# A change to a kernel

A Trainium2 kernel in raw Bass. Each change is traced through the code before it is run; then its result is given, and at the end why.

## The inputs

The reference program's inputs, by name, type and shape:

~~~text
x: float32 [6250, 96]
src: int32 [200000]
dst: int32 [200000]
edge_attr_96: float32 [200000, 96]
L0_gnn_W: float32 [96, 96]
L0_gnn_att_src: float32 [96]
L0_gnn_att_dst: float32 [96]
L0_gnn_bias: float32 [96]
L1_gnn_W_pre: float32 [96, 96]
L1_gnn_b_pre: float32 [96]
L1_gnn_W1: float32 [96, 96]
L1_gnn_b1: float32 [96]
L1_gnn_W2: float32 [96, 96]
L1_gnn_b2: float32 [96]
~~~

## The kernel

This version passes the check below. Parts that the changes do not touch are left out, as marked.

~~~python
from contextlib import ExitStack
import concourse.bass as bass
from concourse import mybir
FP32 = mybir.dt.float32
# ... lines 5 to 10 stand in the diff
P = 128
TILES = 8
SLOTS = 5
RING = 3
WIN = 72
SLIM = 40
SLIM_ROUNDS = 19
FAR = 2.0 ** 50
NEG = -1e30
SLOPE = 0.2
EPS = 1e-5
CB = 4
BOOKED = 5
# ... lines 24 to 29 stand in the diff
    GE = P * TILES
    GROUPS = -(-E // GE)
    ROUNDS = (GROUPS - 1) // SLOTS
    LAST = GROUPS - 1
    LAST_E = E - LAST * GE
    LAST_T = next(t for t in range(1, TILES + 1) if LAST_E % t == 0 and LAST_E // t <= P)
    assert LAST == ROUNDS * SLOTS and LAST_T == TILES // 2
# ... lines 37 to 39 left out
    CHUNKS = -(-N // CN)
    LAST_N = N - (CHUNKS - 1) * CN
    assert LAST_N <= P and CHUNKS % RING == 1
    FULL = N // P
    NP = CHUNKS * CN
    assert NP >= N + WIN
# ... lines 46 to 49 left out
    assert SLIM_G <= TG <= P and 1 < SLIM_ROUNDS < ROUNDS and EVEN < TG - 1
# ... lines 51 to 54 left out
    assert REST_B == CB == 4
    HALF = REST_B // 2
    HALVES = ((0, HALF), (HALF, REST_B))
    LAST_P = (N - FULL * P) // 16 * 16
    assert 0 < LAST_P < N - FULL * P
    STORED = 16 * (MCHUNKS + 5)
    DUE = 16
    assert MCHUNKS < DUE
    MAXW = -(-(N - 1) // SLIM)
    BITS = N.bit_length()
    ctx = ExitStack()
    with ctx:
        def sb(name, shape, dt=FP32):
            return ctx.enter_context(nc.sbuf_tensor(name, shape, dt))
        def sem(name):
            return ctx.enter_context(nc.semaphore(name))
        def sems(name, n):
# ... lines 72 to 77 stand in the diff
        acc = sb("acc", [D1, NP])
        x1 = sb("x1", [P, NP // P, D2])
        src_i = sb("src_i", [P, SLOTS, TILES], INT32)
        src_last = sb("src_last", [P, LAST_T], INT32)
        src_next = sb("src_next", [P, SLOTS, TILES], INT32)
        dst_i = sb("dst_i", [P, SLOTS, TILES], INT32)
        rows = sb("rows", [P, SLOTS, TILES * D2])
        attr = sb("attr", [P, SLOTS, TILES * D])
# ... lines 86 to 97 left out
        no_node = sb("no_node", [P, TILES], INT32)
# ... lines 99 to 126 left out
        rden = sb("rden", [P, 1, CB])
        bst = sb("bst", [P, CB, 6])
        mv = sb("mv", [P, 1, 2 * CB])
        var = sb("var", [P, 2, CB])
# ... lines 131 to 136 stand in the diff
        high = sb("high", [TG, 2])
        steps_i = sb("steps_i", [TG, 2, MAXW], INT32)
        more = sb("more", [TG, 2, MAXW])
        extra = sb("extra", [TG, 2])
# ... lines 141 to 143 left out
        win_tab = sb("win_tab", [1, 3, GROUPS + 1], INT32)
        group_no = sb("group_no", [TG, 2], INT32)
        chunk_end = sb("chunk_end", [TG, MCHUNKS], INT32)
# ... lines 147 to 149 left out
        ready = onehot[0:1, :, :].rearrange("p s n -> p (s n)")[:, 0:ROUNDS * MCHUNKS]\
            .rearrange("p (r c) -> p r c", c=MCHUNKS)
        ready_n = sb("ready_n", [1, ROUNDS + 2])
        due_tab = sb("due_tab", [1, ROUNDS + 1], INT32)
# ... lines 154 to 157 left out
        assert max(b - a for a, b in zip(PIECE, PIECE[1:])) <= PART and ERA % HOTS == 0 and HC >= BOOKED * P
        key_i = sb("key_i", [P, NB], INT32)
# ... lines 160 to 164 left out
        assert at_got + BOOKED * D <= 2 * NP
        h32 = node[:, 0:at_tab].rearrange("p (a d) -> p a d", d=D)
        tab = node[:, at_tab:at_src].bitcast(BF16).rearrange("p (a k d) -> p a k d", k=3, d=D)
        src_all = node[:, at_src:at_src16].bitcast(INT32)
        src16 = node[:, at_src16:at_got].bitcast(INT16).rearrange("p (r e) -> p r e", r=3)
        got = node[:, at_got:at_got + BOOKED * D].rearrange("p (u d) -> p u d", d=D)
        pair = ctx.enter_context(nc.psum_tensor("pair", [P, 2, 512], FP32))
# ... lines 172 to 174 left out
        assert AT_SCORE < CHUNKS - 1
        parts = [(0, 1), (1, 2), (2, 4), (4, 6), (6, 8), (8, CHUNKS - 1)]
        s_x = sems("s_x", len(parts) + 1)
        s_w0 = sem("s_w0")
        s_last = sem("s_last")
        s_w = sem("s_w")
        s_dsts = sem("s_dsts")
        s_const = sem("s_const")
# ... lines 183 to 185 left out
        s_line = sem("s_line")
        s_begun = sem("s_begun")
        s_since = sem("s_since")
        s_tab0 = sem("s_tab0")
# ... lines 190 to 225 left out
        class Edge:
            def __init__(self, n):
                self.src = sems(f"e{n}_src", SLOTS)
                self.dst = sems(f"e{n}_dst", SLOTS)
                self.attr = sems(f"e{n}_attr", SLOTS)
                self.rows = sems(f"e{n}_rows", SLOTS)
# ... lines 232 to 261 left out
        e0, e1 = Edge(0), Edge(1)
        t0, tx = Top("t0"), Top("tx")
        x0_acc, x1_acc = sem("x0_acc"), sem("x1_acc")
        x0_v, x1_v = sem("x0_v"), sem("x1_v")
        e0_far = sem("e0_far")
        e0_part = sem("e0_part")
# ... lines 268 to 273 stand in the diff
        def p_slope(w, n=TILES):
            return pair[:, 0:n // (TILES // 2), 0:TILES // 2 * w].rearrange("p h (j n) -> p h j n", n=w)
        p_node, p_node2 = bank[6], bank[7]
        p_half, p_half2, p_half3 = (bank[6], bank[7]), (bank[5], bank[2]), (bank[0], bank[1])
        p_line = bank[7][0:1, 0:2 * GROUPS]
# ... lines 279 to 282 left out
        p_attr = pair.rearrange("p h n -> p (h n)")[:, 0:TILES * D]
        p_dst1 = pair.rearrange("p h n -> p (h n)")[:, TILES * D:TILES * D + TILES]
        assert SLOTS <= 5 and MN + WIN <= 512
        def place0(u, it):
            return rows_next[:, u, :] if second(it) else rows[:, u, :]
        def rows0(u, it):
            return place0(u, it).rearrange("p (j d) -> p j d", j=TILES)
        def rows1(u):
            return rows[:, u, 0:TILES * D].rearrange("p (j d) -> p j d", j=TILES)
        def tiles_of(g):
            return LAST_T if g is LAST else TILES
# ... lines 294 to 305 left out
        def first(it):
            return isinstance(it, int) and it == 0
        def second(it):
            return isinstance(it, int) and it == 1
        def x_here(eng, c):
            for i, (a, b) in enumerate(parts):
                if a <= c < b:
                    eng.wait_ge(s_x[i], 16)
            if c == CHUNKS - 1:
                eng.wait_ge(s_x[-1], 16)
        def groups(eng, body, after_round=None, alone=0):
            def one(it, w, then):
                for u in range(SLOTS):
                    body(it * SLOTS + u, it, u, (w,) * (SLOTS - u) + (then,) * (u + 1))
                if after_round:
                    after_round(it)
            for it in range(alone):
                one(it, SLIM, SLIM)
            with eng.Fori(alone, SLIM_ROUNDS - 1) as it:
                one(it, SLIM, SLIM)
            one(SLIM_ROUNDS - 1, SLIM, WIN)
            with eng.Fori(SLIM_ROUNDS, ROUNDS - 1) as it:
                one(it, WIN, WIN)
            one(ROUNDS - 1, WIN, WIN)
            return body(LAST, ROUNDS, 0, (WIN,))
        def named(it, u, ws):
            return f"{u}_{ws[0]}_{isinstance(it, int)}_{it is ROUNDS}_{first(it)}_{second(it)}"
        due_regs = {}
        def due_chunks(eng, k):
            return eng.value_load(due_tab[0:1, bass.ds(k, 1)], min_val=0, max_val=(MCHUNKS + 1) * DUE)
        def due(eng, k, body, packed=None):
            if packed is None:
                packed = due_chunks(eng, k)
            with eng.If((packed & (DUE - 1)) > 0):
                if eng not in due_regs:
                    due_regs[eng] = eng.alloc_register("due"), eng.alloc_register("chunk")
                n_reg, chunk_reg = due_regs[eng]
                eng.reg_alu(n_reg, packed, DUE - 1, ALU.bitwise_and)
                eng.reg_alu(chunk_reg, packed, DUE.bit_length() - 1, ALU.logical_shift_right)
                with eng.Fori(0, eng.snap(n_reg, min_val=0, max_val=MCHUNKS)):
                    body(eng.snap(chunk_reg, min_val=0, max_val=MCHUNKS - 1))
                    eng.reg_add(chunk_reg, chunk_reg, 1)
        def rest(eng, body, last, packed=None):
            due(eng, ROUNDS, body, packed)
            last(MCHUNKS)
        def cols(half):
            return slice(half[0] * P, half[1] * P)
        def nodes(c, blocks):
            return bass.ds(c * MN, blocks * P)
        def every_chunk(*stages):
            for t in range(-max(lead for lead, _ in stages), CHUNKS):
                for lead, body in stages:
                    c = t + lead
                    if 0 <= c < CHUNKS:
                        body(c, c % RING, c // RING)
        def gathered(g, it):
# ... lines 362 to 374 stand in the diff
        def fetching(it):
            return it is not ROUNDS and it is not ROUNDS - 1
        MARKED = ((0, 1), (2, 3), (4,), (5, 6), (7,))
        FETCHED = ((0, 1), (2, 3), (4,), (5,), (6, 7))
        def piece(c):
            return slice(PIECE[c], PIECE[c + 1])
        class Steps:
            def __init__(self, eng, s, base, most):
                self.eng, self.s, self.base, self.n, self.most = eng, s, base, 0, most
            def step(self, ins):
                self.n += 1
                assert self.n <= self.most
                ins.then_inc(self.s, 1)
            def wait(self, n=None):
                self.eng.wait_ge(self.s, self.base + (n or self.n))
# ... lines 390 to 392 left out
            def done(self):
                assert self.n == self.most
        block = ctx.enter_context(nc.Block())
        @block.sync
        def _(sp):
            def indices(to, of, u, landed):
                sp.dma_start(to[:, u, :], of[u * GE:(u + 1) * GE].rearrange("(p j) -> p j", j=TILES)).then_inc(landed, 16)
            indices(src_i, src, 0, e0.src[0])
            sp.dma_start(w0x[0:D, 0:D], w0).then_inc(s_w0, 16)
            sp.dma_start(att[:, 0:1], att_src.rearrange("(d a) -> d a", a=1)).then_inc(s_w0, 16)
            sp.dma_start(att[:, 1:2], att_dst.rearrange("(d a) -> d a", a=1)).then_inc(s_w0, 16)
            for i, (a, b) in enumerate(parts[:-1]):
                if i == 3:
                    for u in range(1, SLOTS):
                        indices(src_i, src, u, e0.src[u])
                sp.dma_start(x1[:, a * CB:b * CB, 0:D], x[a * CN:b * CN, :].rearrange("(b p) d -> p b d", p=P))\
                    .then_inc(s_x[i], 16)
            sp.wait_ge(s_fill, 1)
            sp.dma_start(x1[0:LAST_N, (CHUNKS - 1) * CB, 0:D], x[(CHUNKS - 1) * CN:N, :]).then_inc(s_x[-1], 16)
            for u in range(SLOTS):
                indices(dst_i, dst, u, e0.dst[u])
            for u in range(SLOTS):
                sp.wait_ge(e0.src[u], 16)
                sp.dma_start(src_next[:, u, :],
                             src[(SLOTS + u) * GE:(SLOTS + u + 1) * GE].rearrange("(p j) -> p j", j=TILES))\
                    .then_inc(e0.src[u], 16)
# ... lines 419 to 422 left out
            sp.dma_start(b1s[:, :], b1.rearrange("(d a) -> d a", a=1)).then_inc(s_w, 16)
            sp.dma_start(b2s[:, :], b2.rearrange("(d a) -> d a", a=1)).then_inc(s_w, 16)
            sp.dma_start(w0x[D:D1, 0:D], bias0.rearrange("(a d) -> a d", a=1)).then_inc(s_w, 16)
            sp.wait_ge(s_fill, 2)
# ... lines 427 to 432 stand in the diff
                    sp.dma_start(table0[bass.ds(c * CN, CN), :].rearrange("(b p) d -> p b d", p=P),
                                 x1[:, bass.ds(c * CB, CB), :]).then_inc(a_st, 16)
                sp.wait_ge(a_row, CHUNKS)
                sp.dma_start(table0[(CHUNKS - 1) * CN:N, :], x1[0:LAST_N, (CHUNKS - 1) * CB, :]).then_inc(a_st, 16)
            def load_edges(e, attrs):
                def body(g, it, u, ws):
                    n, t = (LAST_E, LAST_T) if g is LAST else (GE, TILES)
                    m = n // t
                    sp.wait_ge(e.free, g + 1)
                    if first(it) and not attrs:
                        return
                    if g is LAST:
                        sp.dma_start(dst_i[:, u, :], no_node[:, :]).then_inc(e.pad, 16)
                        sp.wait_ge(e.pad, 16)
                    elif attrs or not second(it):
                        sp.dma_start(src_i[0:m, u, 0:t], src[bass.ds(g * GE, n)].rearrange("(p j) -> p j", j=t))\
                            .then_inc(e.src[u], 16)
                    sp.dma_start(dst_i[0:m, u, 0:t], dst[bass.ds(g * GE, n)].rearrange("(p j) -> p j", j=t))\
                        .then_inc(e.dst[u], 16)
                    if attrs:
                        sp.dma_start(attr[0:m, u, 0:t * D],
# ... lines 454 to 473 stand in the diff
                    at = ((it + (it is not ROUNDS - 1)) * SLOTS + k) * GE + P * (TILES - 1)
                    sp.dma_start(src_all[:, k * P:(k + 1) * P],
                                 src[bass.ds(at, P)].rearrange("(p e) -> p e", p=1).broadcast_to([P, P]))\
                        .then_inc(g_src, 16)
# ... lines 478 to 480 left out
            def store_end(dram, stored):
                for a, b in ((0, LAST_P), (LAST_P, N - FULL * P)):
                    sp.dma_start(dram[FULL * P + a:FULL * P + b, :], by_block(rowt[:, 0, :])[a:b, REST_B - 1, :])\
                        .then_inc(stored, 16)
            def load_table(c):
# ... lines 486 to 488 left out
                sp.dma_start(h32[:, a:full, :], table1[a * P:full * P, :].rearrange("(a p) d -> p a d", p=P))\
                    .then_inc(landed, 16)
                if full < b:
                    sp.dma_start(h32[0:N - FULL * P, FULL, :], table1[FULL * P:N, :]).then_inc(landed, 16)
# ... lines 493 to 503 stand in the diff
                    sp.wait_ge(m_g, MCHUNKS + 2)
                    store_end(table1, m_st)
                    load_booked_src(it)
                if first(it) and u == SLOTS - 1:
                    sp.wait_ge(h_zero, 1)
                    sp.wait_ge(m_st, STORED)
                    for c in range(ERA):
                        load_table(c)
# ... lines 512 to 518 stand in the diff
            store_end(out, f_st)
        @block.gpsimd
        def _(pool):
            pool.memset(ident[:, :], 0.0).then_inc(s_const, 1)
            pool.wait_ge(s_const, 1)
            pool.affine_select(out=ident[:, :], in_=ident[:, :], compare_op=ALU.not_equal, fill=1.0,
                               base=0, pattern=[[-1, P]], channel_multiplier=1).then_inc(s_const, 1)
            pool.iota(group_no[:, :], pattern=[[SLIM_G, 2]], base=1, channel_multiplier=1)
            pool.iota(chunk_end[:, :], pattern=[[MN, MCHUNKS]], base=MN, channel_multiplier=0)
            pool.iota(steps_i[:, 0, :], pattern=[[SLIM, MAXW]], base=SLIM, channel_multiplier=0)
            pool.iota(steps_i[:, 1, :], pattern=[[WIN, MAXW]], base=WIN, channel_multiplier=0).then_inc(s_const, 1)
            pool.iota(key_i[:, :], pattern=[[P, NB]], base=0, channel_multiplier=1)
            pool.iota(iota[:, 0:CN], pattern=[[1, CN]], base=0, channel_multiplier=0).then_inc(s_const, 1)
            pool.wait_ge(s_const, 4)
# ... lines 533 to 539 stand in the diff
                                                    bass.IndirectOffsetOnAxis(ap=src_last[:, j:j + 1], axis=0))\
                                .then_inc(e.rows[u], 16)
                        return
                    pool.wait_ge(e.src[u], 16 * (it + 1))
                    pool.sem_inc(g_go, 1)
                    if e is e0 and first(it):
                        for j in range(TILES):
                            pool.indirect_dma_start(rows0(u, it)[:, j, 0:D], None, x,
                                                    bass.IndirectOffsetOnAxis(ap=src_i[:, u, j:j + 1], axis=0))\
                                .then_inc(e.rows[u], 16)
# ... lines 550 to 553 left out
                    if e is e0 and second(it):
                        pool.wait_ge(e.rows[u], 16 * TILES)
                        for j in range(TILES):
                            pool.indirect_dma_start(rows_next[:, u, j * width:(j + 1) * width], None, table,
# ... lines 558 to 564 stand in the diff
                return body
            groups(pool, gather(e0, table0, D2), alone=2)
            pool.wait_ge(m_st, STORED)
            groups(pool, gather(e1, table1, D), alone=1)
        @block.scalar
        def _(act):
            for k, n in ((0, TG), (1, TG - 1)):
                for a, b in ((0, EVEN), (EVEN, n)):
                    act.dma_start(dsts[a:b, k, :],
                                  dst[(k * SLIM_G + a) * GE:(k * SLIM_G + b) * GE].rearrange("(p e) -> p e", e=GE))\
                        .then_inc(s_dsts, 16)
            tail = E - LAST * GE
            rep = 64
            assert (GE - tail) % rep == 0 and tail >= rep
            act.dma_start(dsts[TG - 1:TG, 1, 0:tail], dst[LAST * GE:E].rearrange("(p e) -> p e", p=1))\
                .then_inc(s_dsts, 16)
            act.dma_start(dsts[TG - 1:TG, 1, tail:GE].rearrange("p (a b) -> p a b", b=rep),
                          dst[E - rep:E].rearrange("(p a b) -> p a b", p=1, a=1)
                          .broadcast_to([1, (GE - tail) // rep, rep])).then_inc(s_dsts, 16)
            a, b = parts[-1]
            act.dma_start(x1[:, a * CB:b * CB, 0:D], x[a * CN:b * CN, :].rearrange("(b p) d -> p b d", p=P))\
                .then_inc(s_x[len(parts) - 1], 16)
            act.wait_ge(s_const, 4)
            for c in range(1, CHUNKS):
                last = act.activation(iota[:, columns(c)], iota[:, 0:CN], ACT.Copy, bias=float(c * CN))
            last.then_inc(s_const, 1)
            def turned(c, u, r):
                act.wait_ge(a_t, c + 1)
                act.activation(acc[0:D, columns(c)], bank[6][0:D, :], ACT.Copy).then_inc(a_tc, 1)
            def columns0(c, u, r):
                act.wait_ge(a_col, c + 1)
                act.activation(adst[:, columns(c)], bank[u][:, :], ACT.Copy)
# ... lines 597 to 602 stand in the diff
                act.reg_alu(act_lo[u], first, (1 << BITS) - 1, ALU.bitwise_and)
                lo = act.snap(act_lo[u], min_val=0, max_val=N - 1)
                act.wait_ge(e0.dst[u], 16 * (it + 1))
                act.activation(far_dst[:, u, :], dst_i[:, u, :], ACT.Copy, scale=-FAR).then_inc(e0_far, 1)
                act.wait_ge(e0_far, g + 1)
                for j in range(tiles_of(g)):
                    last = act.activation(wide(onehot[:, u, :], w)[:, j, :], iota[:, bass.ds(lo, w)], ACT.Square,
                                          scale=FAR, bias=far_dst[:, u, j:j + 1])
                last.then_inc(t0.away, 1)
            def given(g, it, u, w):
                lo = act.snap(act_lo[u], min_val=0, max_val=N - 1)
                act.wait_ge(t0.shift, g + 1)
                act.activation(p_dst[:, 0:w], adst[:, bass.ds(lo, w)], ACT.Copy)
                if first(it):
                    act.wait_ge(e0_score, g + 1)
                else:
                    act.wait_ge(e0.rows[u], gathered(g, it))
                act.activation(p_src, rows0(u, it)[:, :, D1], ACT.Copy).then_inc(t0.given, 1)
            def weights(g, it, u, ws):
                w = ws[0]
                if g is not LAST and u > 0:
                    away(g + 1, it + (u + 1) // SLOTS, (u + 1) % SLOTS, ws[1])
                act.wait_ge(t0.shift, g + 2)
                act.activation(p_slope(w, tiles_of(g)), by_half(score[:, :], w, tiles_of(g)), ACT.Copy, scale=SLOPE).then_inc(t0.slope, 1)
                act.wait_ge(t0.newp, g + 1)
                act.activation(p_newp[:, 0:w], newp[:, 0:w], ACT.Copy).then_inc(t0.newpb, 1)
                if g is not LAST:
# ... lines 630 to 635 left out
                act.activation(onehot[:, u, 0:tiles_of(g) * w], score[:, 0:tiles_of(g) * w], ACT.Exp).then_inc(t0.w, 1)
                further = act.value_load(win_tab[0:1, 1, bass.ds(g, 1)], min_val=0, max_val=MAXW)
                with act.If(further > 0):
                    before = act.value_load(win_tab[0:1, 2, bass.ds(g, 1)], min_val=0, max_val=GROUPS * MAXW)
# ... lines 640 to 643 left out
                if u == SLOTS - 1 and it is not ROUNDS - 1:
                    away(g + 2, it + 1, 1, ws[2])
            act.wait_ge(s_const, 5)
# ... lines 647 to 649 left out
            def middle(c, blocks=MB):
                table_for(ACT.Tanh, 0)
                act.wait_ge(m_rden, c + 1)
                for b in range(blocks):
                    last = act.activation(rowu[:, 0, b * D:(b + 1) * D], p_node[:, b * D1:b * D1 + D], ACT.Tanh,
                                          scale=rden[:, 0, b:b + 1])
# ... lines 656 to 660 left out
                act.activation(x1[:, bass.ds(c * MB, blocks), 0:D], by_block(xs[:, 0, :])[:, 0:blocks, :], ACT.Copy)
                act.wait_ge(m_x1t, c + 1)
                act.activation(colw[0:D, 0, 0:blocks * P], p_node2[0:D, 0:blocks * P], ACT.Copy).then_inc(m_colw, 1)
                act.wait_ge(m_colw, c + 1)
                act.activation(acc[0:D, nodes(c, blocks)], colw[0:D, 0, 0:blocks * P], ACT.Copy).then_inc(m_acc, 1)
# ... lines 666 to 670 left out
                store(table1, c, m_st)
# ... lines 672 to 677 left out
            def middle_last(c):
                table_for(ACT.Tanh, 0)
                for k, (a, b) in enumerate(HALVES):
                    act.wait_ge(m_rden, c + 1 + k)
                    for i in range(a, b):
                        last = act.activation(rowu[:, 0, i * D:(i + 1) * D],
                                              p_half[k][:, (i - a) * D1:(i - a) * D1 + D], ACT.Tanh,
                                              scale=rden[:, 0, i:i + 1])
# ... lines 686 to 689 left out
                for k, (a, b) in enumerate(HALVES):
                    act.wait_ge(m_x1t, c + 1 + k)
                    act.activation(colw[0:D, 0, cols((a, b))], p_half[k][0:D, 0:HALF * P], ACT.Copy).then_inc(m_colw, 1)
                table_for(ACT.Gelu, 2)
                for k, (a, b) in enumerate(HALVES):
# ... lines 695 to 699 left out
                store_third(table1, m_st)
                act.wait_ge(m_colw, c + 2)
                act.activation(acc[0:D, nodes(c, REST_B)], colw[0:D, 0, 0:REST_B * P], ACT.Copy).then_inc(m_acc, 1)
                act.activation(x1[:, bass.ds(c * MB, REST_B), 0:D], by_block(xs[:, 0, :]), ACT.Copy)
            act.sem_inc(t0.w, 1)
            act.sem_inc(m_st, 16)
            act.sem_inc(f_st, 16)
            act.sem_inc(t0.shift, 1)
# ... lines 708 to 714 left out
            groups(act, weights, middle_due, alone=2)
# ... lines 716 to 730 left out
            def final_last(c):
                table_for(ACT.Gelu, 2)
                for k, (a, b) in enumerate(HALVES):
# ... lines 734 to 736 left out
                for k, (a, b) in enumerate(HALVES):
# ... lines 738 to 746 left out
            def feed(g, it, u):
                act.wait_ge(e1_msg, g + 1)
                act.wait_ge(e1.dst[u], loaded1(it, u))
                act.activation(p_dst1, dst_i[:, u, :], ACT.Copy)
                act.wait_ge(e1.attr[u], loaded1(it, u))
                act.activation(p_attr, attr[:, u, :], ACT.Copy).then_inc(e1_fed, 1)
            def shorten_src(it):
                act.wait_ge(g_src, 16 * BOOKED * (it + 1))
                if not first(it):
                    act.wait_ge(g_hot, it * ERA)
                act.activation(src16[:, :, 0:ROW3], src_all.rearrange("p (r e) -> p r e", r=3), ACT.Copy)\
                    .then_inc(g_src16, 1)
            def ahead(g, it, u, ws):
                if first(it):
                    if u == 0:
                        shorten_src(it)
                    for c in MARKED[u]:
                        act.wait_ge(h_in[min(c, ERA - 2)], 16 if c < ERA - 2 else 48)
                        act.activation(tab[:, piece(c), 0, :], h32[:, piece(c), :], ACT.Copy).then_inc(h_hi, 1)
                        act.wait_ge(h_rest, c + 1)
# ... lines 767 to 772 stand in the diff
                    shorten_src(it + 1)
            act.sem_inc(e1_msg, 1)
            act.sem_inc(g_src16, 1)
            act.wait_ge(h_zero, 1)
            feed(0, 0, 0)
            groups(act, ahead, final_due, alone=1)
# ... lines 779 to 781 left out
        def _(pe):
            pe.wait_ge(s_w0, 16 * 3)
            pe.wait_ge(s_const, 2)
# ... lines 785 to 803 left out
            def lines(c, u, r):
                if c == AT_LINES:
                    pe.wait_ge(s_tab0, 1)
                    for k, n in enumerate(TAB_G):
# ... lines 808 to 811 left out
                    pe.transpose(p_begun, begun[:, :, :].rearrange("p c k -> p (c k)"), ident[0:TG, 0:TG])\
                        .then_inc(s_line, 1)
                if c == AT_WINDOWS + 1:
                    pe.wait_ge(s_begun, 1)
# ... lines 816 to 831 left out
            def attend(g, it, u, ws):
                w = ws[0]
                further = pe.value_load(win_tab[0:1, 1, bass.ds(g, 1)], min_val=0, max_val=MAXW)
                with pe.If(further > 0):
                    before = pe.value_load(win_tab[0:1, 2, bass.ds(g, 1)], min_val=0, max_val=GROUPS * MAXW)
# ... lines 837 to 843 left out
                if g is LAST:
# ... lines 845 to 868 left out
            groups(pe, attend, alone=2)
            def unread(n):
                for _ in range(n):
                    pe.matmul(bank[0][:, 0:P], ident[:, :], ones[:, 0:P], start=True, stop=True)
            def middle_last(c):
                for k, (a, b) in enumerate(HALVES):
# ... lines 875 to 880 left out
                for k, (a, b) in enumerate(HALVES):
# ... lines 882 to 886 left out
                for k, (a, b) in enumerate(HALVES):
# ... lines 888 to 894 left out
            pe.matmul(p_acc1, zeros[:, 0:D], zeros[:, 0:WIN], start=True, stop=True).then_inc(e1.acc, 1)
# ... lines 896 to 900 left out
            def fetch(it, c):
                pe.wait_ge(g_hot, it * ERA + c + 1)
                if first(it):
# ... lines 904 to 906 left out
                for i, a in enumerate(range(PIECE[c], PIECE[c + 1])):
                    for t in range(BOOKED):
# ... lines 909 to 923 left out
            def gather_sum(g, it, u, ws):
                w = ws[0]
                if g is LAST:
                    unread(10)
                elif it is ROUNDS - 1 and u == SLOTS - 1:
                    pe.wait_ge(g_out, (ROUNDS - 1) * 2 + 1)
                    unread(12)
                pe.wait_ge(e1_hot, g + 1)
                pe.wait_ge(e1_msg, g + 2)
                pe.wait_ge(e1.free, g + SLOTS)
                window1(p_acc1, onehot[:, u, :], u, e1.acc, w, tiles_of(g))
                further = pe.value_load(win_tab[0:1, 1, bass.ds(g, 1)], min_val=0, max_val=MAXW)
# ... lines 936 to 947 left out
            pe.wait_ge(e1.free, GROUPS + SLOTS)
# ... lines 949 to 966 left out
        def _(v):
            v.sem_inc(e0.free, SLOTS - 1)
            v.sem_inc(e1.free, SLOTS - 1)
            v.sem_inc(a_peak, RING)
            v.memset(x1[:, N // P:NP // P, 0:D], 0.0).then_inc(s_fill, 1)
# ... lines 972 to 984 left out
            v.wait_ge(s_w0, 16 * 3)
# ... lines 986 to 996 left out
            def rows_made(c, u, r):
                x_here(v, c)
                chunk = x1[:, bass.ds(c * CB, CB), :]
                v.tensor_tensor(by_block(rowu[:, u, :]), chunk[:, :, 0:D],
                                w0src[:, None, :].broadcast_to([P, CB, D]), ALU.mult).then_inc(a_v, 1)
# ... lines 1002 to 1004 left out
            def score_column(u):
                v.wait_ge(e0.rows[u], 16 * TILES)
# ... lines 1007 to 1010 left out
            def spans():
                v.wait_ge(s_dsts, 16 * 6)
                v.wait_ge(s_const, 3)
# ... lines 1014 to 1025 left out
                v.tensor_reduce(extra[:, :], more[:, :, :], AX.X, ALU.add).then_inc(s_tab0, 1)
# ... lines 1027 to 1032 left out
            def windows_made():
                v.wait_ge(s_line, 1)
                v.tensor_reduce(begun_col[:, :], p_begun, AX.X, ALU.max)
                v.tensor_copy(line[:, :, :].rearrange("p a g -> p (a g)"), p_line).then_inc(s_begun, 1)
                v.wait_ge(s_begun, 1)
                v.tensor_copy(win_tab[:, 1, 0:GROUPS], line[:, 1, :])
                v.scalar_tensor_tensor(win_tab[:, 0, 0:GROUPS], line[:, 1, :], float(1 << BITS), line[:, 0, :], ALU.mult, ALU.add)
                v.tensor_tensor_scan(upto[:, :], run[:, :], line[:, 1, :], 0.0, ALU.mult, ALU.add).then_inc(s_v, 1)
                v.wait_ge(s_v, 5)
                v.tensor_tensor(win_tab[:, 2, 0:GROUPS], upto[:, :], line[:, 1, :], ALU.subtract).then_inc(s_tab, 1)
            def due_made():
                v.wait_ge(s_since, 1)
                v.wait_ge(s_const, 5)
# ... lines 1046 to 1053 left out
                v.tensor_reduce(ready_n[:, 1:ROUNDS + 1], ready[:, :, :], AX.X, ALU.add).then_inc(s_v, 1)
                v.wait_ge(s_v, 8)
                v.scalar_tensor_tensor(due_tab[:, :], ready_n[:, 0:ROUNDS + 1], DUE - 1.0, ready_n[:, 1:ROUNDS + 2],
                                       ALU.mult, ALU.add).then_inc(s_tab, 1)
# ... lines 1058 to 1111 left out
            def attend(g, it, u, ws):
# ... lines 1113 to 1136 left out
                st.link(v.tensor_tensor(acc[:, before_here], acc[:, before_here], fade[:, (u - 1) % SLOTS, 0:w], ALU.mult))
# ... lines 1138 to 1144 left out
                with v.If(further > 0):
                    before = v.value_load(win_tab[0:1, 2, bass.ds(g, 1)], min_val=0, max_val=GROUPS * MAXW)
                    v.reg_mov(at_reg, lo)
                    with v.Fori(0, further) as k:
# ... lines 1149 to 1151 left out
                        at = v.snap(at_reg, min_val=0, max_val=N - 1)
                        nx = v.snap(before + k, min_val=0, max_val=GROUPS * MAXW)
                        there = bass.ds(at, w)
                        sx = Steps(v, x0_v, nx * STEPSX, STEPSX)
                        scores(sx, at, it, u, w)
                        largest(tx, w)
                        shift(sx, at, w)
                        top_node(sx, tx, nx + 1, w)
                        v.scalar_tensor_tensor(wide(score, w), wide(score, w), SLOPE, wide(score, w), ALU.mult, ALU.max)
# ... lines 1161 to 1168 left out
                        sx.link(v.tensor_tensor(acc[:, there], acc[:, there], fade_x[:, 0:w], ALU.mult))
                        sx.link(v.tensor_tensor(acc[:, there], acc[:, there], px_acc0[:, 0:w], ALU.add))
                        sx.done()
                if g is not LAST:
                    set_window(lo, after, (u + 1) % SLOTS)
                return lo
            def normed(st, y, blocks, made, rooted, n, to, given):
# ... lines 1176 to 1178 left out
                v.sem_inc(s_mark, 1)
# ... lines 1180 to 1182 left out
                here = slice(0, blocks)
# ... lines 1184 to 1187 left out
                st.link(v.scalar_tensor_tensor(newton[:, here], var[:, 0, here], -0.5, rstd[:, 0, here],
                                               ALU.mult, ALU.mult))
                st.link(v.tensor_tensor(newton[:, here], newton[:, here], rstd[:, 0, here], ALU.mult))
                st.link(v.scalar_tensor_tensor(rstd[:, 0, here], newton[:, here], 1.5, rstd[:, 0, here],
                                               ALU.add, ALU.mult))
                for b in range(blocks):
                    last = v.tensor_scalar(to[:, b, :], y[:, b, :], mv[:, 0, 2 * b:2 * b + 1], rstd[:, 0, b:b + 1],
                                           ALU.subtract, ALU.mult)
# ... lines 1196 to 1212 left out
            def normed_last(st, y, made, rooted, n, to, given):
# ... lines 1214 to 1220 left out
                st.link(v.scalar_tensor_tensor(newton[:, :], var[:, 0, :], -0.5, rstd[:, 0, :], ALU.mult, ALU.mult))
                st.link(v.tensor_tensor(newton[:, :], newton[:, :], rstd[:, 0, :], ALU.mult))
                st.link(v.scalar_tensor_tensor(rstd[:, 0, :], newton[:, :], 1.5, rstd[:, 0, :], ALU.add, ALU.mult))
                for half in HALVES:
                    for b in range(*half):
                        last = v.tensor_scalar(to[:, b, :], y[:, b, :], mv[:, 0, 2 * b:2 * b + 1], rstd[:, 0, b:b + 1],
                                               ALU.subtract, ALU.mult)
                    last.then_inc(given, 1)
            def middle_last(c):
# ... lines 1230 to 1233 left out
                for k, (a, b) in enumerate(HALVES):
# ... lines 1235 to 1239 left out
                for k, (a, b) in enumerate(HALVES):
# ... lines 1241 to 1250 left out
            prev = groups(v, attend, middle_due, alone=2)
            left = due_chunks(v, ROUNDS)
            v.wait_ge(e0.acc, GROUPS + 1)
            v.tensor_tensor(acc[:, bass.ds(prev, WIN)], acc[:, bass.ds(prev, WIN)], fade[:, 0, :], ALU.mult).then_inc(s_v, 1)
# ... lines 1255 to 1259 left out
            v.memset(src_all[:, BOOKED * P:HC], 0).then_inc(h_zero, 1)
            v.wait_ge(m_acc, MCHUNKS + 1)
            v.sem_inc(g_done, 1)
            v.sem_inc(g_out, 1)
            v.sem_inc(f_var, 1)
            v.tensor_copy(key[:, :], key_i[:, :])
            def marks(it, c):
                if c == 0:
                    v.wait_ge(g_src16, it + 2)
                if not first(it) or c >= HOTS:
                    v.wait_ge(g_done, it * ERA + c - HOTS + 2)
                for i, a in enumerate(range(PIECE[c], PIECE[c + 1])):
# ... lines 1272 to 1284 left out
                last.then_inc(g_out, 1)
            def marked(g, it, u, lo, w):
                v.wait_ge(e1_fed, g + 1)
                v.tensor_tensor(wide(onehot[:, u, :], w), over_window(p_dst1, w),
                                over_tiles(iota[:, bass.ds(lo, w)], w), ALU.is_equal).then_inc(e1_hot, 1)
# ... lines 1290 to 1295 stand in the diff
                return v.tensor_tensor(rows[:, u, at], got[:, u, :], p_attr[:, at], ALU.mult)
            def added(g, prev, w):
                v.wait_ge(e1.acc, g + 1)
                here = bass.ds(prev, w)
                v.tensor_tensor(acc[0:D, here], acc[0:D, here], p_acc1[:, 0:w], ALU.add).then_inc(e1.free, 1)
            def message(g, it, u, ws):
                w = ws[0]
                lo, further, prev = window(u, "1_" + named(it, u, ws))
                if booked(it, u) and u == 0:
# ... lines 1305 to 1307 left out
                    taken(it, range(1))
                    multiplied_fetched(it, u).then_inc(e1_msg, 1)
                    taken(it, range(1, BOOKED))
                else:
# ... lines 1312 to 1318 stand in the diff
                    before = v.value_load(win_tab[0:1, 2, bass.ds(g, 1)], min_val=0, max_val=GROUPS * MAXW)
                    v.reg_mov(at_reg, lo)
                    with v.Fori(0, further) as k:
                        v.reg_add(at_reg, at_reg, w)
                        at = v.snap(at_reg, min_val=0, max_val=N - 1)
                        v.tensor_tensor(wide(onehot_x, w), over_window(dst_i[:, u, :], w),
                                        over_tiles(iota[:, bass.ds(at, w)], w), ALU.is_equal).then_inc(x1_hot, 1)
                        v.wait_ge(x1_acc, before + k + 1)
                        v.wait_ge(e1.free, g + SLOTS)
                        v.tensor_tensor(acc[0:D, bass.ds(at, w)], acc[0:D, bass.ds(at, w)], px_acc1[:, 0:w], ALU.add)\
                            .then_inc(x1_v, 1)
                        v.wait_ge(x1_v, before + k + 1)
                if fetching(it):
                    for c in MARKED[u]:
                        if first(it):
# ... lines 1334 to 1336 left out
                if g is not LAST:
                    set_window(lo, after, (u + 1) % SLOTS)
                if u == SLOTS - 1 and it is not ROUNDS - 1:
                    next_reg = v.alloc_register("next_" + named(it, u, ws))
                    v.reg_alu(next_reg, after, (1 << BITS) - 1, ALU.bitwise_and)
                    marked(g + 1, it + 1, 0, v.snap(next_reg, min_val=0, max_val=N - 1), ws[1])
                    multiplied(it + 1, 0, TILES - 1)
# ... lines 1344 to 1356 left out
            def final_due(it):
                v.wait_ge(e1.free, it * SLOTS + 2 * SLOTS - 1)
                due(v, it, final)
            set_window(0, load_window(0), 0)
            prev = groups(v, message, final_due, alone=1)
            left = due_chunks(v, ROUNDS)
            v.wait_ge(e1.acc, GROUPS + 1)
            v.wait_ge(e1.free, GROUPS + SLOTS - 1)
            v.tensor_tensor(acc[0:D, bass.ds(prev, WIN)], acc[0:D, bass.ds(prev, WIN)], p_acc1, ALU.add)\
                .then_inc(e1.free, 1)
            v.wait_ge(e1.free, GROUPS + SLOTS)
            def final_last(c):
                st = Steps(v, f_v, c * 7, 9)
                for k, half in enumerate(HALVES):
# ... lines 1371 to 1374 left out
                for k, (a, b) in enumerate(HALVES):
# ... lines 1376 to 1383 left out
_INS = ['x', 'src', 'dst', 'edge_attr_96', 'L0_gnn_W', 'L0_gnn_att_src', 'L0_gnn_att_dst', 'L0_gnn_bias',
        'L1_gnn_W_pre', 'L1_gnn_b_pre', 'L1_gnn_W1', 'L1_gnn_b1', 'L1_gnn_W2', 'L1_gnn_b2']
def kernel(**inputs):
# ... lines 1387 to 1392 left out
    for name in _INS:
        a = _np.ascontiguousarray(inputs[name])
        arrays[f"in_{name}_dram"] = a
        args.append(nc.dram_tensor(f"in_{name}_dram", a.shape, _mybir.dt.from_np(a.dtype), kind="ExternalInput").ap())
    shape = inputs['x'].shape
    args.append(nc.dram_tensor("out_0_dram", shape, _mybir.dt.float32, kind="ExternalOutput").ap())
# ... lines 1399 to 1401 left out
~~~

## The check

Each version is built for the chip and then run in the instruction-level simulator with its race detector on. The run must end, and the outputs must be finite and agree with the reference within bounds. A version can fail by a data race, a semaphore race, a deadlock, NaN or inf, wrong values, a read of memory that it has not written, or a refusal by the build. The simulator fills memory that was never written with NaN and refuses most reads of bytes that still belong to an earlier tile.

## Change 1, to the kernel above

~~~diff
--- before.py
+++ after.py
@@ -5,6 +5,7 @@
 INT32 = mybir.dt.int32
 INT16 = mybir.dt.int16
 BF16 = mybir.dt.bfloat16
+BYTE = mybir.dt.uint8
 ALU = mybir.AluOpType
 ACT = mybir.ActivationFunctionType
 AX = mybir.AxisListType
@@ -24,6 +25,7 @@
 PART = 7
 ROW3, ROW3_PITCH = 214, 216
 HOTS = 2
+BY_SYNC = 56
 def gnn(nc, x, src, dst, edge_attr, w0, att_src, att_dst, bias0, w_pre, b_pre, w1, b1, w2, b2, out):
     N, D = x.shape
     E = src.shape[0]
@@ -72,6 +74,7 @@
             return [sem(f"{name}{i}") for i in range(n)]
         table0 = nc.dram_tensor("table0", (N, D2), FP32, kind="Internal").ap()
         table1 = nc.dram_tensor("table1", (N, D), FP32, kind="Internal").ap()
+        row_at = nc.dram_tensor("row_at", (ROUNDS, P), INT32, kind="Internal").ap()
         iota = sb("iota", [P, NP], mybir.dt.int16)
         node = sb("node", [P, 2 * NP])
         adst, peak = node[:, 0:NP], node[:, NP:2 * NP]
@@ -131,6 +134,10 @@
         rstd = sb("rstd", [P, 1, CB])
         newton = sb("newton", [P, CB])
         unused = sb("unused", [1, 4])
+        single = sb("single", [P, D])
+        sync_at = sb("sync_at", [1, BY_SYNC], INT32)
+        act_at = sb("act_at", [1, P - BY_SYNC], INT32)
+        made_at = attr[0:ROUNDS, SLOTS - 1, 0:P].bitcast(INT32)
         dsts = attr[0:TG, :, :].rearrange("p s n -> p (s n)")[:, 0:2 * GE].bitcast(INT32)\
             .rearrange("p (k e) -> p k e", k=2)
         low = sb("low", [TG, 2])
@@ -268,6 +275,12 @@
         e0_score = sem("e0_score")
         e1_hot, e1_msg, x1_hot = sem("e1_hot"), sem("e1_msg"), sem("x1_hot")
         e1_fed = sem("e1_fed")
+        e1_sync_row, SYNC_ROW = s_w0, 16 * 3
+        e1_sync_at, SYNC_AT = s_x[0], 16
+        e1_act_row, ACT_ROW = s_dsts, 16 * 6
+        e1_act_at, ACT_AT = s_x[len(parts) - 1], 16
+        e1_single, SINGLE = s_tab0, 1
+        e1_sync_go, e1_act_go = s_line, s_begun
         p_top, p_topb, p_newp = bank[0][0:WIN, 0:P], bank[1][:, 0:WIN], bank[1][:, P:P + WIN]
         p_acc0, px_acc0 = bank[2][0:D1, 0:WIN], bank[2][0:D1, P:P + WIN]
         p_src, p_dst = bank[5][:, 0:TILES], bank[5][:, P:P + WIN]
@@ -362,13 +375,21 @@
             return 16 * (TILES * it + (LAST_T if g is LAST else TILES))
         def booked(it, u):
             return u < BOOKED and it is not ROUNDS and not first(it)
+        def rowed(it, u):
+            return u == SLOTS - 1 and not first(it) and it is not ROUNDS - 1 and it is not ROUNDS
+        assert BOOKED == SLOTS
+        def row_bytes(eng, reg):
+            at = eng.snap(reg, True, min_val=0, max_val=(N - 1) * D * 4)
+            return table1.rearrange("n d -> (n d)").bitcast(BYTE)[bass.ds(at, D * 4)].rearrange("(a b) -> a b", a=1)
+        def row_place(p):
+            return single[p:p + 1, :].bitcast(BYTE)
         def loaded1(it, u):
-            if u >= BOOKED:
-                return 16 * (it + 1)
+            if u == SLOTS - 1:
+                return 48 * it + 16 if it is not ROUNDS - 1 else 48 * it
             return 32 * ROUNDS if it is ROUNDS else 32 * it + 16
         def gathered1(it, u):
-            if u >= BOOKED:
-                return 16 * TILES * (it + 1)
+            if u == SLOTS - 1:
+                return 16 * ((TILES - 2) * it + TILES + (it is ROUNDS - 1))
             if it is ROUNDS:
                 return 16 * ((TILES - 1) * (ROUNDS - 1) + TILES + LAST_T)
             return 16 * ((TILES - 1) * it + TILES)
@@ -427,6 +448,8 @@
             sp.dma_start(acc[D:D1, :].rearrange("o (a b) -> o a b", b=P), ones[0:NP // P, :]).then_inc(s_w, 16)
             sp.dma_start(src_last[0:LAST_E // LAST_T, :], src[LAST * GE:E].rearrange("(p j) -> p j", j=LAST_T))\
                 .then_inc(s_last, 16)
+            sp.dma_start(made_at, src[0:ROUNDS * SLOTS * GE].rearrange("(r e) -> r e", r=ROUNDS)[:, SLOTS * GE - 2 * P:SLOTS * GE - P])\
+                .then_inc(s_last, 16)
             def store_table():
                 with sp.Fori(0, CHUNKS - 1) as c:
                     sp.wait_ge(a_row, c + 1)
@@ -454,20 +477,49 @@
                                      edge_attr[bass.ds(g * GE, n), :].rearrange("(p j) d -> p (j d)", j=t))\
                             .then_inc(e.attr[u], 16)
                 return body
-            def load_booked(g, u):
-                cut = P * (TILES - 1)
+            def load_booked(g, it, u):
+                t = TILES - 1 - rowed(it, u)
+                cut = P * t
                 sp.wait_ge(e1.free, g + 1)
-                sp.dma_start(src_i[:, u, 0:TILES - 1], src[bass.ds(g * GE, cut)].rearrange("(p j) -> p j", j=TILES - 1))\
+                sp.dma_start(src_i[:, u, 0:t], src[bass.ds(g * GE, cut)].rearrange("(p j) -> p j", j=t))\
                     .then_inc(e1.src[u], 16)
-                sp.dma_start(dst_i[:, u, 0:TILES - 1], dst[bass.ds(g * GE, cut)].rearrange("(p j) -> p j", j=TILES - 1))\
+                sp.dma_start(dst_i[:, u, 0:t], dst[bass.ds(g * GE, cut)].rearrange("(p j) -> p j", j=t))\
                     .then_inc(e1.dst[u], 16)
-                sp.dma_start(dst_i[:, u, TILES - 1:TILES], dst[bass.ds(g * GE + cut, P)].rearrange("(p j) -> p j", j=1))\
-                    .then_inc(e1.dst[u], 16)
-                sp.dma_start(attr[:, u, 0:(TILES - 1) * D],
-                             edge_attr[bass.ds(g * GE, cut), :].rearrange("(p j) d -> p (j d)", j=TILES - 1))\
+                for j in range(t, TILES):
+                    sp.dma_start(dst_i[:, u, j:j + 1], dst[bass.ds(g * GE + P * j, P)].rearrange("(p j) -> p j", j=1))\
+                        .then_inc(e1.dst[u], 16)
+                sp.dma_start(attr[:, u, 0:t * D],
+                             edge_attr[bass.ds(g * GE, cut), :].rearrange("(p j) d -> p (j d)", j=t))\
                     .then_inc(e1.attr[u], 16)
-                sp.dma_start(attr[:, u, (TILES - 1) * D:TILES * D], edge_attr[bass.ds(g * GE + cut, P), :])\
-                    .then_inc(e1.attr[u], 16)
+                for j in range(t, TILES):
+                    sp.dma_start(attr[:, u, j * D:(j + 1) * D], edge_attr[bass.ds(g * GE + P * j, P), :])\
+                        .then_inc(e1.attr[u], 16)
+            SHARE = -(-BY_SYNC // SLOTS)
+            PORTION = [(k * SHARE, min((k + 1) * SHARE, BY_SYNC)) for k in range(SLOTS)]
+            def fetch_rows(it, portion):
+                a, b = PORTION[portion]
+                if portion == 0:
+                    sp.wait_ge(e1_sync_at, SYNC_AT + 16 * it)
+                    sp.wait_ge(e1_single, SINGLE + it - 1)
+                    sp.sem_inc(e1_sync_go, 1)
+                regs = [sp.alloc_register(f"row{k}_{it}") for k in range(a, b)]
+                sp.load(regs, sync_at[0:1, a:b])
+                for k, reg in enumerate(regs, a):
+                    sp.dma_start(row_place(k), row_bytes(sp, reg)).then_inc(e1_sync_row, 16)
+            def load_rows(it, u):
+                if first(it) or it is ROUNDS:
+                    return
+                if u < START and not second(it):
+                    fetch_rows(it - 1, SLOTS - START + u)
+                if it is ROUNDS - 1:
+                    return
+                if u == START - 1:
+                    if second(it):
+                        sp.wait_ge(e1_act_at, ACT_AT + 16)
+                    sp.dma_start(sync_at[:, :], row_at[bass.ds(it, 1), 0:BY_SYNC]).then_inc(e1_sync_at, 16)
+                if u >= START:
+                    fetch_rows(it, u - START)
+            START = 3
             def load_booked_src(it):
                 sp.wait_ge(g_src16, it + 1)
                 for k in range(BOOKED):
@@ -493,11 +545,12 @@
             plain = load_edges(e1, True)
             def load1(g, it, u, ws):
                 if booked(it, u):
-                    load_booked(g, u)
+                    load_booked(g, it, u)
                 else:
                     plain(g, it, u, ws)
                 if u == 0 and it is not ROUNDS and not first(it):
                     load_booked_src(it)
+                load_rows(it, u)
                 if first(it) and u == SLOTS - 2:
                     sp.wait_ge(m_g, MCHUNKS + 1)
                     store_half(table1, m_st)
@@ -512,7 +565,7 @@
             store_table()
             groups(sp, load_edges(e0, False), alone=2)
             sp.wait_ge(e0.free, GROUPS + SLOTS)
-            groups(sp, load1, alone=1)
+            groups(sp, load1, alone=2)
             sp.wait_ge(f_o, MCHUNKS + 1)
             store_half(out, f_st)
             sp.wait_ge(f_o, MCHUNKS + 2)
@@ -533,7 +586,7 @@
             def gather(e, table, width):
                 def body(g, it, u, ws):
                     if g is LAST:
-                        pool.wait_ge(s_last, 16)
+                        pool.wait_ge(s_last, 16 * 2)
                         pool.wait_ge(e.free, LAST + 1)
                         for j in range(LAST_T):
                             pool.indirect_dma_start(rows[:, u, j * width:(j + 1) * width], None, table,
@@ -558,7 +611,7 @@
                                                     bass.IndirectOffsetOnAxis(ap=src_next[:, u, j:j + 1], axis=0))\
                                 .then_inc(e.rows[u], 16)
                         return
-                    for j in range(TILES - (e is e1 and booked(it, u))):
+                    for j in range(TILES - (e is e1 and booked(it, u) + rowed(it, u))):
                         pool.indirect_dma_start(rows[:, u, j * width:(j + 1) * width], None, table,
                                                 bass.IndirectOffsetOnAxis(ap=src_i[:, u, j:j + 1], axis=0))\
                             .then_inc(e.rows[u], 16)
@@ -597,6 +650,10 @@
                 act.activation(zcol[:, u, :], bank[3 + u][:, :], ACT.Copy, scale=SLOPE).then_inc(a_colc, 1)
             act.sem_inc(a_tc, 1)
             every_chunk((1, turned), (0, columns0))
+            act.wait_ge(s_last, 16 * 2)
+            act.activation(made_at, made_at, ACT.Copy, scale=float(D * 4)).then_inc(s_const, 1)
+            act.wait_ge(s_const, 6)
+            act.dma_start(row_at, made_at).then_inc(e1_act_at, 16)
             act_lo = [act.alloc_register(f"window{u}") for u in range(SLOTS)]
             def away(g, it, u, w):
                 first = act.value_load(win_tab[0:1, 0, bass.ds(g, 1)], min_val=0, max_val=(MAXW + 1) << BITS)
@@ -767,6 +824,26 @@
                         act.activation(tab[:, piece(c), 1, :], h32[:, piece(c), :], ACT.Copy).then_inc(h_mid, 1)
                 if g is not LAST:
                     feed(g + 1, it + (u + 1) // SLOTS, (u + 1) % SLOTS)
+                if rowed(it, SLOTS - 1):
+                    if u == 0:
+                        load_row_numbers(it)
+                    if u < SLOTS - 1:
+                        fetch_rows(it, u)
+            def load_row_numbers(it):
+                if second(it):
+                    act.wait_ge(e1_act_at, ACT_AT + 16)
+                act.dma_start(act_at[:, :], row_at[bass.ds(it, 1), BY_SYNC:P]).then_inc(e1_act_at, 16)
+            def fetch_rows(it, part):
+                share = (P - BY_SYNC) // 4
+                if part == 0:
+                    act.wait_ge(e1_act_at, ACT_AT + 16 * (1 + it))
+                    act.wait_ge(e1_single, SINGLE + it - 1)
+                    act.sem_inc(e1_act_go, 1)
+                regs = [act.alloc_register(f"row{part}_{k}_{it}") for k in range(share)]
+                act.load(regs, act_at[0:1, part * share:(part + 1) * share])
+                for k, reg in enumerate(regs, part * share):
+                    act.dma_start(row_place(BY_SYNC + k), row_bytes(act, reg)).then_inc(e1_act_row, 16)
+            assert (P - BY_SYNC) % 4 == 0
             def final_due(it):
                 due(act, it, final)
                 if fetching(it):
@@ -1290,6 +1367,11 @@
             def multiplied(it, u, tiles):
                 v.wait_ge(e1.rows[u], gathered1(it, u))
                 return v.tensor_tensor(rows[:, u, 0:tiles * D], rows[:, u, 0:tiles * D], p_attr[:, 0:tiles * D], ALU.mult)
+            def multiplied_row(it, u):
+                v.wait_ge(e1_sync_row, SYNC_ROW + 16 * BY_SYNC * it)
+                v.wait_ge(e1_act_row, ACT_ROW + 16 * (P - BY_SYNC) * it)
+                at = slice((TILES - 2) * D, (TILES - 1) * D)
+                v.tensor_tensor(rows[:, u, at], single[:, :], p_attr[:, at], ALU.mult).then_inc(e1_single, 1)
             def multiplied_fetched(it, u):
                 v.wait_ge(g_out, it * 2 + (u > 0))
                 at = slice((TILES - 1) * D, TILES * D)
@@ -1312,7 +1394,9 @@
                     marked(g, it, u, lo, w)
                     if booked(it, u):
                         multiplied_fetched(it, u)
-                    multiplied(it, u, tiles_of(g) - booked(it, u)).then_inc(e1_msg, 1)
+                    if rowed(it, u):
+                        multiplied_row(it, u)
+                    multiplied(it, u, tiles_of(g) - booked(it, u) - rowed(it, u)).then_inc(e1_msg, 1)
                     added(g, prev, w)
                 after = None if g is LAST else load_window(g + 1)
                 with v.If(further > 0):
~~~

### Trace

1. Inventory, in diff order.
- `BYTE`; `BY_SYNC = 56`; DRAM `row_at` [ROUNDS, P]; SBUF `single`, `sync_at`, `act_at`. `made_at` aliases `attr[0:ROUNDS, SLOTS-1, 0:P]`.
- Semaphore aliases: `s_w0`, `s_x[0]`, `s_dsts`, `s_x[len(parts)-1]`, `s_tab0`, `s_line`, `s_begun`.
- `rowed`, `row_bytes`, `row_place`; new `loaded1` and `gathered1` for u = 4.
- SP: `made_at` load on `s_last`; `load_booked` takes `it`; `fetch_rows`, `load_rows`; `load1` now runs with `alone=2`.
- Pool: the `s_last` wait becomes 32, and one gather fewer when rowed.
- ACT: scales `made_at`, stores it to `row_at`, then `load_row_numbers` and `fetch_rows` in `ahead`.
- DVE: `multiplied_row`, and one tile fewer in `multiplied`.

2. Counts for slot 4. `e1.dst[4]`: round 0 adds 16. A rowed round adds 16 + 2·16 = 48. Round ROUNDS-1 adds 32. After round 1 it is 64 = 48·1+16. After ROUNDS-1 it is 16 + 48(ROUNDS-2) + 32 = 48(ROUNDS-1). Both match `loaded1`; `attr` counts alike. Gathers: 8, then 6 per rowed round, then 7, which gives `16 * ((TILES - 2) * it + TILES + 1)`. These agree.

3. Which rows? `made_at` takes columns `SLOTS*GE - 2P : SLOTS*GE - P` of each round, which is tile 6 of slot 4. In `load_booked`, t = 6 and j = 6 puts dst and attr at g·GE + 768, the same edges. Tile 7 stays booked. `multiplied_row` writes columns 6D:7D, and `multiplied` covers 0:6D. The product reads the right data.

4. Byte offset: D·4 times a node number. ScalarE computes in FP32; the offset stays exact below 2^24. `iota` is int16, so node numbers stay under 32768, and with D near 96 the product is at most about 12.6 million. Exact.

5. `s_const` reaches 6. The fifth increment is on ACT behind a wait for 4, and the sixth is behind it on the same strict FIFO engine, so `wait_ge(s_const, 5)` is not met without the iota work. Closed.

6. `s_last`: two DMAs share it, and both printed waiters ask for 32. Closed.

7. SP fetching. Portions are (0,12), (12,24), (24,36), (36,48), (48,56). In round it, u = 2 loads `sync_at`; u = 3, 4 issue portions 0, 1; u = 0, 1, 2 of the next round issue 2, 3, 4. At u = 2 the fetch precedes the reload of `sync_at`, so the register reads come first. At it = 1: `s_x[0]` 16 to 32, wait 16+16·1 = 32. `e1_single` wait is 1, already there; at it = 2 it is 2, after the first `multiplied_row`. At ROUNDS-1 the last portions of ROUNDS-2 go out and nothing is loaded.

8. Does DVE wait for rows that SP cannot issue? The last portion of round it comes in `load1` for group 5it+7, behind `e1.free >= 5it+8`. `e1.free` starts at 4 and `added(g)` brings it to g+5, so message 5it+3 supplies 5it+8, one message before `multiplied_row(it)`. ACT issues part 3 at u = 3 after `e1_msg >= 5it+5`, supplied by message 5it+3. No cycle.

9. Row totals: SP adds 16·56 per round on top of 48, ACT 16·72 on top of 96, and DVE waits for the full totals. The next round's DMAs wait on `e1_single`, so they cannot fill an earlier wait. The sums run to tens of thousands; the Trainium skill does not state a semaphore's largest value.

10. ACT's row numbers. `act.dma_start(row_at, made_at).then_inc(e1_act_at, 16)` takes `s_x[5]` from 16 to 32. Who waits for 32 before reading `row_at`? SP does, at `if second(it): sp.wait_ge(e1_act_at, ACT_AT + 16)`, and its round 1 is a Python integer because `load1` now has `alone=2`. ACT has `if second(it): act.wait_ge(e1_act_at, ACT_AT + 16)` too, but its call is `groups(act, ahead, final_due, alone=1)`, which the diff leaves alone. There round 1 is the first trip of `Fori(1, SLIM_ROUNDS - 1)`, so `it` is a loop value. `second(it)` requires `isinstance(it, int)` and is False. No ACT round emits that wait.

11. So ACT's first `act.dma_start(act_at[:, :], row_at[bass.ds(it, 1), BY_SYNC:P])` follows the DRAM write on one queue with no completion wait. The skill page "DMA: Bandwidth & Descriptors" says that a DMA reading what an earlier DMA wrote must wait on the first one's semaphore, since queue order does not order them. The next ACT wait, 16+16·2 = 48, covers both only after the read is issued. SP's wait for 32 can likewise be filled partly by the second DMA's increments.

12. Is there an indirect order? ACT's later table1 stores finish before layer 1 (`pool.wait_ge(m_st, STORED)`), and the same page says a semaphore write lands behind earlier writes of that SDMA engine. On silicon the data has then very likely landed. But that order is not carried by the semaphore of the `row_at` DMA. The passing code itself puts `sp.wait_ge(e.pad, 16)` between two same-queue DMAs to one buffer.

13. `made_at` has the same gap: SP's round-0 load of `attr` slot 4 waits only on `e1.free >= 5`, while the `row_at` DMA reads that slot and its completion has no waiter yet. Only the indirect chain of step 12 covers it. `dsts` uses the first 2·GE columns and slot 4 begins at 4·TILES·D (3072 if D is 96), so those do not meet.

14. New SBUF is under 1 KiB per partition. Partition-0 register loads and one-row DMA places at `single[p:p+1]` are legal; byte counts are D·4 on both sides.

15. Forecast: arithmetic and progress hold. The weakest place is `row_at` and `made_at` around ACT's DMA, whose guard disappears for ACT since round 1 is not a Python integer there. A data race is the likeliest failure, a semaphore race on `e1_act_at` next; a pass needs the checker to credit the indirect queue order.

Verdict before the run: it fails with a data race (chance of passing: 36 in 100).

### Result

The version failed with a semaphore race.

~~~text
SemaphoreRace: Activation (I-6051) increments semaphore 105:s_x5 from 32 to 48 and is not ordered after SP (I-345)'s wait for it >= 32, which can be met by Activation (I-2639) (incremented it to 32) and also by this update: on hardware the wait may pass after either.
~~~

## Trying a fix

Steps 10 and 11 found this fault. Semaphore `s_x5` is `e1_act_at`: I-2639 is likely the `row_at` store, I-6051 the first `act_at` load, I-345 SP's wait for 32. Step 13's gap on `made_at` is mended by the same unconditional ACT wait before layer 1.

~~~diff
--- before.py
+++ after.py
@@ -831,6 +831,4 @@
                         fetch_rows(it, u)
             def load_row_numbers(it):
-                if second(it):
-                    act.wait_ge(e1_act_at, ACT_AT + 16)
                 act.dma_start(act_at[:, :], row_at[bass.ds(it, 1), BY_SYNC:P]).then_inc(e1_act_at, 16)
             def fetch_rows(it, part):
@@ -849,4 +847,5 @@
                 if fetching(it):
                     shorten_src(it + 1)
+            act.wait_ge(e1_act_at, ACT_AT + 16)
             act.sem_inc(e1_msg, 1)
             act.sem_inc(g_src16, 1)
~~~

ACT now waits for 32 before `feed(0, 0, 0)`, so the increment to 48 follows both increments that SP's wait counts. SP's overwrite of `attr` slot 4 follows DVE's first message, which waits for `e1_fed` and so for the completed `row_at` DMA. Only that DMA, issued much earlier, must complete, so no cycle arises and no count changes. What remains is a fault that this one hid, in the row fetches or the reused semaphores. Chance of passing: 77 in 100.

The patched version passed the check.

The run confirms that the semaphore race is gone; it was not run on a chip. The patch cures the fault: ACT waits for 32 before it can raise the semaphore to 48. It gives up only ACT freedom to enter layer 1 before the `row_at` store completes. A wait for `ACT_AT + 16 * it` in `load_row_numbers` would also order the increment, but would leave `made_at` to the chain of step 12. No run tested either hunk alone.

## Why change 1 failed

The deciding rule concerns a wait for at least a count. An increment that it did not count is safe if ordered after the wait, or after the increments that it did count. Before the change, the printed lines raised `s_x[len(parts) - 1]` once, by the load of `x`, and `x_here` waited only for that 16. The change lets ACT's first `act_at` load raise it to 48 with no printed wait that orders this after SP's wait for 32 or after the `row_at` store's increment to 32.

On a chip, the skill page "DMA: Bandwidth & Descriptors" lets two DMAs in flight on one semaphore fill a wait early. That needs the `row_at` store, issued in layer 0, to be still unfinished in layer 1.

The trace in hindsight. The forecast named the wrong kind of failure, though the pair was seen. Step 11 ends with "SP's wait for 32 can likewise be filled partly by the second DMA's increments", which is the reported fault, but treats it as a side remark. Step 15 then ranks the data race first. Steps 10 and 11 showed that no ACT wait orders the increment to 48 after the store's increment. No step asked whether it was ordered after SP's wait.

Steps 11 to 13 also named ACT's unguarded read of `row_at` and SP's reload of the `made_at` bytes. The failing run reported the semaphore, so it confirms neither. In the patched version one ACT wait orders both: ACT's read by program order, SP's reload through `e1_fed` and `e1.free`. The slot-4 and row counts of steps 2, 7 and 9 recount correctly.

To carry over. When a semaphore is raised past a count that something waits for, check for each such wait that every increment it does not count is ordered after that wait, or after the increments that it counts, not just that the value is reached.
